# A change to a kernel

A Trainium2 kernel in raw Bass. Each change is traced through the code before it is run; then its result is given, and at the end why.

## The inputs

The reference program's inputs, by name, type and shape:

~~~text
x: float32 [4, 512, 512]
ctx_1024: float32 [4, 512, 256]
L0_attn_wq: float32 [512, 512]
L0_attn_wk: float32 [512, 512]
L0_attn_wv: float32 [512, 512]
L0_attn_wo: float32 [512, 512]
L0_attn_fq1_w: float32 [32, 32]
L0_attn_fq1_b: float32 [32]
L0_attn_fq2_w: float32 [32, 32]
L0_attn_fq2_b: float32 [32]
L0_attn_fk1_w: float32 [32, 32]
L0_attn_fk1_b: float32 [32]
L0_attn_fk2_w: float32 [32, 32]
L0_attn_fk2_b: float32 [32]
L0_attn_norm_w: float32 [32]
L0_xattn_in_proj_w: float32 [512, 256]
L0_xattn_conv_w: float32 [512, 1, 4]
L0_xattn_conv_b: float32 [512]
L0_xattn_x_proj_w: float32 [48, 512]
L0_xattn_dt_proj_w: float32 [512, 16]
L0_xattn_dt_proj_b: float32 [512]
L0_xattn_A_log: float32 [512, 16]
L0_xattn_D: float32 [512]
L0_ffn_gate_w: float32 [2048, 512]
L0_ffn_gate_b: float32 [2048]
L0_ffn_val_w: float32 [2048, 512]
L0_ffn_val_b: float32 [2048]
L0_ffn_out_w: float32 [512, 2048]
L0_ffn_out_b: float32 [512]
~~~

## The kernel

This version passes the check below. Parts that the changes do not touch are left out, as marked.

~~~python
from contextlib import ExitStack
import concourse.bass as bass
from concourse import mybir
fp32 = mybir.dt.float32
bf16 = mybir.dt.bfloat16
fp8 = mybir.dt.float8e4
ALU = mybir.AluOpType
ACT = mybir.ActivationFunctionType
AX = mybir.AxisListType
P = 128
BATCH, L, D = 4, 512, 512
CTX = 256
# ... lines 13 to 15 left out
TT = L // P
# ... lines 17 to 20 left out
HID = 2048
HC = HID // 512
# ... lines 23 to 34 left out
class Signal:
    def __init__(self, ctx, nc, name, per_row):
        self.sem = ctx.enter_context(nc.semaphore(name))
        self.per_row = per_row
    def at(self, b, n=None):
        return self.sem, b * self.per_row + (self.per_row if n is None else n)
class Banks:
# ... lines 42 to 69 left out
    def drained_at(self, *key):
        k, r = self.place[key]
        return self.drained_sem[k], r + 1
# ... lines 73 to 110 left out
def ffn_products(f, b):
    out = []
    for t in range(TT):
        for c in range(HC):
            out += [(f, "G", t, c), (f, "V", t, c)]
            if t == TT - 1 and b is not None and b + 1 < BATCH:
# ... lines 117 to 119 left out
            if b is not None and t == 0 and c == HC - 1:
                out += [(b, "ms", 0)]
        if t:
            out += [(f, "O", t - 1)]
    return out
def last_products(f):
    out = [((f, "wo", 0), (0,)), ((f, "ms", GROUPS - 1), (3,))] + [((f, "wo", t), (t,)) for t in range(1, TT)]
    row = [(f, "yT", t) for t in range(TT)] + [(f, "xqT", 0), (f, "rT", 0)]
    for t in range(TT):
        for c in range(HC):
# ... lines 130 to 134 left out
        if t:
            row += [(f, "O", t - 1)]
    row += [(f, "hT", TT - 1, j) for j in range(HC)] + [(f, "O", TT - 1)]
    return out + [(key, (0, 1, 2, 3, 4)) for key in row]
def all_products():
# ... lines 140 to 147 left out
    for b in range(1, BATCH + 1):
# ... lines 149 to 160 left out
        out += on(every, [(f, "yT", t) for t in range(TT)])
# ... lines 162 to 166 left out
        held = row.index((f, "G", *HEAD_NORM_AT)) + 4
# ... lines 168 to 173 left out
        out += on(every, [(f, "O", TT - 1)])
# ... lines 175 to 285 left out
    at, n = [], first
# ... lines 287 to 297 left out
def units_at(b, point):
    return () if b is None else UNIT_AT[b].get(point, ())
def spreads_at(b, point):
    return () if b is None else SPREAD_AT[b].get(point, ())
def decays_at(b, point):
    return () if b is None else DECAY_AT[b].get(point, ())
# ... lines 304 to 308 left out
def decoder_layer(nc, x, ctxT, wqT, wkT, wvT, woT, fmaps, fbias, normw, inT, convw, convb, xpT, dtpT, dtb, alog,
                  dskip, wffn, ffbias, outb, ident, ident16, id96, causal, headones, out, parts):
    ctx = ExitStack()
    with ctx:
# ... lines 313 to 361 left out
        X2 = sb("X2", [P, TT, D])
# ... lines 363 to 365 left out
        CT = X1[:, 0:CTX // P, :]
# ... lines 367 to 404 left out
        XROWS = [part(2560, 2048).rearrange("p (t d) -> p t d", t=TT)] + [X2] * (BATCH - 1)
# ... lines 406 to 411 left out
        halves = [X2[:, 2 * i:2 * i + 2, :].rearrange("p a b -> p (a b)") for i in range(2)]
# ... lines 413 to 441 left out
        R = Banks(ctx, nc, "bank", 5, all_products())
# ... lines 443 to 454 left out
        ctx_loaded = signal("ctx_loaded", 16)
        out_stored = signal("out_stored", 16 * TT)
# ... lines 457 to 506 left out
        def _(sp):
            def context(b):
                sp.dma_start(CT, ctxT[b].rearrange("(k p) t -> p k t", p=P)).then_inc(ctx_loaded.sem, 16)
            def c_row(u):
                b, _, n = unit(u)
                if u % UNITS == 0:
                    sp.wait_ge(*c_stored.at(b))
                if u >= 2:
                    sp.wait_ge(*hc_done.at(0, u - 1))
                sp.dma_start(CROW[u % 2][:, :], c_rows[b, n].partition_broadcast(P)).then_inc(c_loaded[u % 2].sem, 16)
            def store_c(b):
                sp.wait_ge(*R.drained_at(b, "xdbl"))
                sp.dma_start(c_rows[b], XBC[N:2 * N, :]).then_inc(c_stored.sem, 16)
            def load_abs(i):
                if i >= len(ABS_STAGE):
                    sp.wait_ge(abs_done, i - len(ABS_STAGE) + 1)
                sp.dma_start(ABS_STAGE[i % len(ABS_STAGE)], wffn[i]).then_inc(w_abs[i % len(ABS_STAGE)], 16)
            def load_tern(j):
                before = [m for m in range(j) if tern_buffer(m) == tern_buffer(j)]
                if before:
                    sp.wait_ge(tern_done, before[-1] + 1)
                else:
                    sp.wait_ge(abs_done, WCH)
                sp.dma_start(TERN_STAGE[tern_buffer(j)], wffn[j]).then_inc(w_tern[tern_buffer(j)], 16)
            def residual_rows(b):
                if b + 1 < BATCH:
                    sp.wait_ge(*sp_step.at(b + 1, 6))
                else:
                    sp.wait_ge(*R.drained_at(b, "k2", 1))
                sp.dma_start(X1[:, :, :], x[b].rearrange("(t p) d -> p t d", p=P)).then_inc(x_loaded.sem, 16)
            def norm_rows(b):
                if b == 1:
                    sp.wait_ge(tern_done, WCH)
                else:
                    sp.wait_ge(*out_stored.at(b - 2))
                sp.dma_start(XROWS[b][:, :, :], x[b].rearrange("(t p) d -> p t d", p=P)).then_inc(xb_loaded.sem, 16)
            def result_rows(f, t):
                sp.wait_ge(*R.drained_at(f, "O", t))
                sp.dma_start(out[f, t * P:(t + 1) * P, :], X2[:, t, :]).then_inc(out_stored.sem, 16)
            context(0)
            sp.dma_start(WIN[:, :, :], inT.rearrange("(k p) n -> p k n", p=P)).then_inc(w_xin, 16)
            for dst, src in ((CW[:, :, :], convw), (CB[:, :], convb)):
                sp.dma_start(dst, src).then_inc(w_conv, 16)
            for dst, src in ((ACOL[:, :, :], alog), (WXP[:, :, :], xpT.rearrange("(k p) n -> p k n", p=P)),
                             (WDT, dtpT), (DTB[:, :], dtb), (DSK[:, :], dskip), (ID96[:, :], id96)):
                sp.dma_start(dst, src).then_inc(w_in, 16)
            sp.dma_start(XROWS[0], x[0].rearrange("(t p) d -> p t d", p=P)).then_inc(xb_loaded.sem, 16)
            for dst, src in ((IDF[:, :], ident), (IDB[:, :], ident16), (CAUSAL[:, :], causal),
                             (HONES[:, :], headones), (FM[:, :, :], fmaps),
                             (FB[:, :], fbias), (NW[:, :], normw), (OUTB[:, :], outb.partition_broadcast(P)),
                             (BIAS[:, :], ffbias)):
                sp.dma_start(dst, src).then_inc(w_misc, 16)
            for dst, src in ((WQ, wqT), (WK, wkT), (WV, wvT), (WO, woT)):
                sp.dma_start(dst[:, :, :], src.rearrange("(k p) n -> p k n", p=P)).then_inc(w_attn, 16)
            for i in range(len(ABS_STAGE)):
                load_abs(i)
            store_c(0)
            c_row(0)
            c_row(1)
            sp.wait_ge(*sp_step.at(0, 3))
            context(1)
            sp.wait_ge(bias_parts, 7)
            for j in range(3):
                sp.dma_start(parts[j].rearrange("g (p n) -> (g p) n", p=64), BPART[:, j, :])\
                  .then_inc(parts_stored, 16)
            sp.wait_ge(parts_stored, 16 * 3)
            for g in range(2):
                for i in range(3):
                    sp.dma_start(BROW[64 * g + 3 * i:64 * g + 3 * i + 3, :], parts[:, g, :]).then_inc(brow_loaded, 16)
            for j in range(UNITS):
                if j + 2 == UNITS:
                    store_c(1)
                c_row(j + 2)
                for i in abs_at(j):
                    if i + len(ABS_STAGE) < WCH:
                        load_abs(i + len(ABS_STAGE))
                if j == 14:
                    for m in range(4):
                        load_tern(m)
                for m in tern_at(j):
                    if m + 4 < WCH:
                        load_tern(m + 4)
            residual_rows(0)
            norm_rows(1)
# ... lines 591 to 604 stand in the diff
                    if b * UNITS + j + 2 < TOTAL:
                        c_row(b * UNITS + j + 2)
                if b + 1 < BATCH:
                    residual_rows(b)
            for t in range(TT):
                result_rows(BATCH - 1, t)
            sp.wait_ge(*out_stored.at(BATCH - 1))
        @block.tensor
        def _(pe):
            def product(key, terms, ready=()):
                R.begin(*key)
                for r in (R.free_at(*key), *ready):
                    pe.wait_ge(*r)
                for n, (o, lhs, rhs, start) in enumerate(terms):
                    last = pe.matmul(o, lhs, rhs, start=start, stop=n == len(terms) - 1)
                last.then_inc(R.full(*key), 1)
            def over_k(o, pairs):
                return [(o, lhs, rhs, n == 0) for n, (lhs, rhs) in enumerate(pairs)]
            def xin(b, e):
                key = (b, "xin", e)
                product(key, over_k(R.bank(*key)[:, :], [(WIN[:, k, e * P:(e + 1) * P], CT[:, k, :])
                                                         for k in range(CTX // P)]),
                        [ctx_loaded.at(b)])
            def xdbl(b):
                key = (b, "xdbl")
                product(key, over_k(R.bank(*key)[0:2 * N + RANK, :], [(WXP[:, k, :], U[:, k, :]) for k in range(KT)]),
                        [u_ready.at(b)])
            def step_size(b, e):
                key = (b, "dt", e)
                product(key, over_k(R.bank(*key)[:, :], [(WDT[:, e * P:(e + 1) * P], XBC[2 * N:, :])]),
                        [R.drained_at(b, "xdbl")])
            def transposes(key, source, ready):
                o = R.bank(*key)
                R.begin(*key)
                for r in (R.free_at(*key), *ready):
                    pe.wait_ge(*r)
                for i in range(KT):
                    last = pe.transpose(o[:, i * P:(i + 1) * P], source(i), IDF[:, :])
                last.then_inc(R.full(*key), 1)
            def normed_T(b, k):
                transposes((b, "xnT", k), lambda t: XROWS[b][:, t, k * P:(k + 1) * P], [xn_ready.at(b)])
            def qk(b, name, g):
                w, key = {"q": WQ, "k": WK}[name], (b, name, g)
                product(key, over_k(R.bank(*key)[:, :],
                                    [(w[:, k, g * P:(g + 1) * P], XNT[:, k, :]) for k in range(KT)]),
                        R.all_drained_at(*((b, "xnT", k) for k in range(KT))))
            def v(b, g):
                key = (b, "v", g)
                o = R.bank(*key)
                R.begin(*key)
                pe.wait_ge(*R.free_at(*key))
                for t in range(TT):
                    for k in range(KT):
                        last = pe.matmul(o[:, t * P:(t + 1) * P], XNT[:, k, t * P:(t + 1) * P],
                                         WV[:, k, g * P:(g + 1) * P], start=k == 0, stop=k == KT - 1)
                last.then_inc(R.full(*key), 1)
            def feature(b, i, g):
                key = (b, ("q1", "q2", "k1", "k2")[i], g)
                of = "qk"[i // 2]
                product(key, over_k(R.bank(*key)[:, :], [(FM[:, i, :], homes(b, g)[of])]), [R.drained_at(b, of, g)])
            def keys_T(b, g):
                transposes((b, "kfT", g), lambda c: homes(b, g)["kf"][:, c * P:(c + 1) * P], [R.drained_at(b, "k2", g)])
            def kv(b, g):
                key, at = (b, "kv", g), homes(b, g)
                o = R.bank(*key)
                R.begin(*key)
                for r in (R.free_at(*key), R.drained_at(b, "kfT", g), R.drained_at(b, "v", g)):
                    pe.wait_ge(*r)
                for c in range(TT - 1):
                    last = pe.matmul(o[:, c * P:(c + 1) * P], at["kfn"][:, c, :], at["v"][:, c, :],
                                     start=True, stop=True)
                last.then_inc(R.full(*key), 1)
            def scores(b, g, pair):
                heads, at = (2 * pair, 2 * pair + 1), homes(b, g)
                for h in heads:
                    R.begin(b, "S", g, h)
                for r in R.all_drained_at((b, "k2", g)):
                    pe.wait_ge(*r)
                for h in heads:
                    pe.wait_ge(*R.free_at(b, "S", g, h))
# ... lines 685 to 692 left out
            def attend(b, g, pair):
# ... lines 694 to 703 left out
                for h in heads:
                    pe.wait_ge(*R.drained_at(b, "S", g, h))
# ... lines 706 to 716 left out
            def project(b, t):
                key = (b, "wo", t)
                product(key, over_k(R.bank(*key)[:, :],
                                    [(OT[:, k, t * P:(t + 1) * P], WO[:, k, :]) for k in range(KT)]),
                        [R.drained_at(b, "o", GROUPS - 1)])
            def project_first(b, t):
                key = (b, "wo", t)
                R.begin(*key)
                for r in (R.free_at(*key), R.drained_at(b, "o", GROUPS - 2)):
# ... lines 726 to 729 left out
            def project_last(b, t):
                key = (b, "wo", t)
                pe.wait_ge(*R.drained_at(b, "o", GROUPS - 1))
                pe.matmul(R.bank(*key)[:, :], OT[:, KT - 1, t * P:(t + 1) * P], WO[:, KT - 1, :], start=False, stop=True,
                          skip_group_check=True).then_inc(R.full(*key), 1)
            def mixer_T_blocks(b):
                for t in range(TT):
                    R.begin(b, "yT", t)
                    pe.wait_ge(*R.free_at(b, "yT", t))
                for e in range(KT):
                    pe.wait_ge(*yg_ready.at(b, e + 1))
                    for t in range(TT):
                        last = pe.transpose(R.bank(b, "yT", t)[:, e * P:(e + 1) * P], Z[:, e, t * P:(t + 1) * P],
                                            IDF[:, :])
                        if e == KT - 1:
                            last.then_inc(R.full(b, "yT", t), 1)
# ... lines 746 to 753 left out
            def mixer_T(b, t):
                transposes((b, "yT", t), lambda e: Z[:, e, t * P:(t + 1) * P], [yg_ready.at(b)])
# ... lines 756 to 804 left out
            def down(f, t):
                key = (f, "O", t)
                o = R.bank(*key)[:, :]
                R.begin(*key)
                for r in (*R.all_drained_at(*((f, "hT", t, j) for j in range(HC))), R.free_at(*key)):
# ... lines 810 to 873 left out
            def step(b, f):
                new = b is not None
                front = new and b + 1 < BATCH
                mean_square(f, GROUPS - 1)
                if new:
# ... lines 879 to 886 left out
                if new:
# ... lines 888 to 900 left out
                if new:
# ... lines 902 to 906 left out
                if new:
# ... lines 908 to 915 left out
                if new:
# ... lines 917 to 919 left out
                for t in range(TT):
                    for c in range(HC):
                        up(f, t, c)
                        if t == TT - 1 and front:
# ... lines 924 to 927 left out
                        if new and t == 0 and c == HC - 1:
# ... lines 929 to 935 left out
                if front:
# ... lines 937 to 940 left out
                if new:
                    v(b, 1)
                down(f, TT - 1)
                if new:
                    attention(b)
            def last_row(f):
# ... lines 947 to 961 left out
                for t in range(TT):
                    for c in range(HC):
# ... lines 964 to 971 left out
                for j in range(HC):
# ... lines 973 to 980 left out
        def _(act):
# ... lines 982 to 990 left out
            def silu_u(b, e):
                act.wait_ge(*R.drained_at(b, "xin", e))
# ... lines 993 to 1015 left out
            def decay(u):
# ... lines 1017 to 1020 left out
                elif decay_before[u] is not None:
# ... lines 1022 to 1060 left out
                act.wait_ge(*R.full_at(b, "o", g))
                act.activation(OT[:, g, :], R.bank(b, "o", g)[:, :], ACT.Square).then_inc(sq_ready.sem, 1)
            def rms(b, g):
                key = (b, "ms", g)
                act.wait_ge(*R.full_at(*key))
                act.activation(OT[:, g, :], R.bank(*key)[:, :], ACT.Ln, bias=EPSC[:, :], scale=1.0 / DK)\
                   .then_inc(R.drained(*key), 1)
                act.wait_ge(*R.drained_at(*key))
                act.activation(OT[:, g, :], OT[:, g, :], ACT.Exp, scale=-0.5).then_inc(rms_ready.sem, 1)
            def gate_z(b, t):
                act.wait_ge(*nmr_step.at(b, t + 1 if b + 1 == BATCH else 1))
                act.activation(Z[:, t, :], X1[:, t, :], ACT.Silu, bias=NMR[:, t:t + 1],
                               scale=RSTD[1][:, t:t + 1]).then_inc(sz_ready.sem, 1)
            def rows_T(f):
                key = (f, "rT")
                drain(key, RT[:, :, :].rearrange("p t r -> p (t r)"), R.bank(*key)[:, :].bitcast(bf16)[:, 0:TT * P])
                for k in range(KT):
                    integers((f, "xqT", k), XQT[:, k, :])
            def rstd_tiles(f, i, lo, hi):
                n = 1 if lo == 0 else 2
                act.wait_ge(*ln_stats[i].at(f, 2 * hi))
                act.activation(LNV[1][:, lo:hi], MV[1][:, lo:hi, 1], ACT.Ln, bias=EPSC[:, :]).then_inc(ln_log[i].sem, 1)
                act.wait_ge(*ln_log[i].at(f, n))
                act.activation(RSTD[1][:, lo:hi], LNV[1][:, lo:hi], ACT.Exp, scale=-0.5).then_inc(ln_rstd[i].sem, 1)
            def round_tile(f, t):
                act.wait_ge(*q_step.at(f, 8 * t + 4))
                act.activation(OT[:, t, :], OT[:, t, :], ACT.Identity, bias=MAGICC[:, :], scale=SXQ[:, t:t + 1])\
                   .then_inc(xr_ready.sem, 1)
                key = (f, "xqT", t)
                act.wait_ge(*R.full_at(*key))
                act.activation(XQT[:, :, t * P:(t + 1) * P], R.bank(*key)[:, :].rearrange("p (k q) -> p k q", k=KT),
                               ACT.Identity, bias=MAGICN[:, :]).then_inc(R.drained(*key), 1)
                key = (f, "rT", t)
                drain(key, RT[:, t, :], R.bank(*key)[:, :].bitcast(bf16)[:, 0:P])
            def integers(key, dst):
                act.wait_ge(*R.full_at(*key))
                act.activation(dst, R.bank(*key)[:, :], ACT.Identity, bias=MAGICN[:, :])\
                   .then_inc(R.drained(*key), 1)
            def hidden_T(f, t, j):
                quarter = HK // HC
                integers((f, "hT", t, j), HT[:, j * quarter:(j + 1) * quarter, :].rearrange("p k t -> p (k t)"))
            def gate(f, t, c):
                n = t * HC + c
                act.wait_ge(*R.full_at(f, "G", t, c))
                if n >= 2:
                    act.wait_ge(*R.drained_at(f, "V", (n - 2) // HC, (n - 2) % HC))
                act.activation(G[n % 2], R.bank(f, "G", t, c)[:, :], ACT.Silu, scale=SDQ[:, 0, t:t + 1])\
                   .then_inc(R.drained(f, "G", t, c), 1)
            def round_rows(f):
                act.wait_ge(*q_step.at(f, 4))
                for t in range(TT):
                    act.activation(OT[:, t, :], OT[:, t, :], ACT.Identity, bias=MAGICC[:, :], scale=SXQ[:, t:t + 1])\
                       .then_inc(xr_ready.sem, 1)
            def round_hidden(f, t):
                act.wait_ge(*h_step.at(f, 6 * (t + 1)))
                for half in range(2):
                    h = hidden_half(t, half)
                    act.activation(h, h, ACT.Identity, bias=MAGICC[:, :], scale=HAM[:, 3, t:t + 1])\
                       .then_inc(hr_ready.sem, 1)
            def ternary(j):
                act.wait_ge(tern_scaled, j + 1)
                if j >= 16:
                    act.wait_ge(tern_done, j - 1)
                act.activation(W8[:, j, :], TERN_STAGE[tern_buffer(j)], ACT.Sign, bias=MAGICN[:, :],
                               saturate=False).then_inc(tern_done, 1)
            def ternary_scaled(j):
                src, w = TERN_STAGE[tern_buffer(j)], j // WPC
                loads = sum(tern_buffer(m) == tern_buffer(j) for m in range(j + 1))
                if j == 0:
                    act.wait_ge(gam_step, 3)
                act.wait_ge(w_tern[tern_buffer(j)], 16 * loads)
                act.activation(src, src, ACT.Identity, bias=MAGICC[:, :], scale=GAI[:, w:w + 1]).then_inc(tern_scaled, 1)
            def abs_sums(i):
                act.wait_ge(w_abs[i % len(ABS_STAGE)], 16 * (i // len(ABS_STAGE) + 1))
                act.wait_ge(abs_done, i)
                stage = ABS_STAGE[i % len(ABS_STAGE)]
                act.activation(stage, stage, ACT.Abs, accum_out=ABS[:, i:i + 1])\
                   .then_inc(abs_done, 1)
            def exp_and_log():
                act.preload_act_table_set("natural_log_exp_and_others")
# ... lines 1141 to 1146 stand in the diff
                if not b and not g:
                    act.wait_ge(*sp_step.at(0, 6))
                drain((b, name, g), homes(b, g)[name], R.bank(b, name, g)[:, :])
            def x_proj(b):
                drain((b, "xdbl"), XBC[:, :], R.bank(b, "xdbl")[0:2 * N + RANK, :])
            def attention(b, f):
                for g in range(first_group(b), GROUPS):
                    more = g + 1 < GROUPS
                    first_factor(b, g, 0)
                    decays(b, "a", g, 0)
                    first_factor(b, g, 1)
                    if g > first_group(b):
                        square(b, g - 1)
                    decays(b, "a", g, 1)
                    if more:
                        projection(b, g + 1, "q")
                    if g > first_group(b):
                        rms(b, g - 1)
                    if b + 1 < BATCH and g == 2:
                        step_size(b + 1, 0)
                        step_size(b + 1, 1)
# ... lines 1168 to 1178 stand in the diff
                    decays(b, "a", g, 5)
                    if more:
                        values(b, g + 1)
                    decays(b, "a", g, 6)
                square(b, GROUPS - 1)
                if b and b + 1 < BATCH:
                    rstd(b + 1, 0)
            def first_row():
                tap(0, 0)
                tap(0, 1)
                tap(0, 2)
                silu_u(0, 0)
                tap(0, 3)
                for e in range(1, KT):
                    silu_u(0, e)
                exp_and_log()
                act.wait_ge(w_in, W_IN)
                act.activation(ACOL[:, :, :], ACOL[:, :, :], ACT.Exp).then_inc(setup_a, 1)
                x_proj(0)
                for e in range(2):
                    step_size(0, e)
                    logs(0, e)
                rstd(0, 0)
                for e in range(2, KT):
                    step_size(0, e)
                    logs(0, e)
                act.wait_ge(setup_v, SETUP_V - 3)
                decay(0)
                decay(1)
                skip_term(0, 0)
                normed_columns(0)
                skip_term(0, 1)
                decays(0, "r", 0)
                act.wait_ge(setup_v, SETUP_V)
                projection(0, 0, "q")
                projection(0, 0, "k")
                decays(0, "r", 1)
                values(0, 0)
                decays(0, "r", 2)
                for e in range(KT):
                    tap(1, e)
                decays(0, "r", 3)
                for e in range(KT):
                    silu_u(1, e)
                exp_and_log()
                skip_term(1, 0)
                x_proj(1)
                attention(0, None)
                ternary(WCH - 1)
            def step(b, f):
                new = b is not None
                front = new and b + 1 < BATCH
                rms(f, GROUPS - 1)
                if new:
                    decays(b, "r", 0)
                    for e in (2, 3):
                        step_size(b, e)
                    if b > 1:
                        normed_columns(b)
                    decays(b, "r", 1)
                    for e in (2, 3):
                        logs(b, e)
                    decays(b, "r", 2)
                rstd(f, 1)
                for t in range(TT):
                    gate_z(f, t)
                exp_and_log()
                if b == 1:
                    rstd(b, 0)
                decays(b, "r", 3)
                if b == 1:
                    normed_columns(b)
                if new:
                    projection(b, 0, "q")
                    projection(b, 0, "k")
                    values(b, 0)
                decays(b, "r", 4)
                if new:
                    first_factor(b, 0, 0)
# ... lines 1258 to 1263 stand in the diff
                if new:
                    projection(b, 1, "q")
                if new:
                    skip_term(b, 1)
                else:
                    act.preload_act_table_set("silu_and_others")
                round_rows(f)
                decays(b, "r", 7)
                rows_T(f)
                if new:
                    projection(b, 1, "k")
                    square(b, 0)
                decays(b, "r", 8)
                if new:
                    decays(b, "q")
                    act.preload_act_table_set("silu_and_others")
                for t in range(TT):
                    for c in range(HC):
                        gate(f, t, c)
                        if t == TT - 1 and front:
                            tap(b + 1, c)
                        if t and c >= 2:
                            for j in quarters(c - 2):
                                hidden_T(f, t - 1, j)
                        if t == TT - 1 and front and c:
# ... lines 1289 to 1294 stand in the diff
                            rms(b, 0)
                        decays(b, "x", t)
                        act.preload_act_table_set("silu_and_others")
                if new:
                    round_hidden(f, TT - 1)
                if front:
                    silu_u(b + 1, KT - 1)
                    skip_term(b + 1, 0)
                if new:
                    exp_and_log()
                    decays(b, "e")
                for j in quarters(0):
                    hidden_T(f, TT - 1, j)
                if front:
                    x_proj(b + 1)
                for j in quarters(1):
                    hidden_T(f, TT - 1, j)
                if new:
                    values(b, 1)
                    attention(b, f)
            def last_row(f):
                decays(BATCH, "t", 0)
                rms(f, GROUPS - 1)
                decays(BATCH, "t", 1)
                rstd_tiles(f, 1, 0, TT - 1)
                decays(BATCH, "t", 2)
                act.preload_act_table_set("silu_and_others")
                for t in range(TT - 1):
                    gate_z(f, t)
                exp_and_log()
                rstd_tiles(f, 1, TT - 1, TT)
                act.preload_act_table_set("silu_and_others")
                gate_z(f, TT - 1)
                exp_and_log()
                rstd_tiles(f, 2, 0, 1)
                round_tile(f, 0)
                rstd_tiles(f, 2, 1, TT)
                act.preload_act_table_set("silu_and_others")
                for t in range(TT):
                    for c in range(HC):
                        gate(f, t, c)
                        if c == 1 and t + 1 < TT:
                            round_tile(f, t + 1)
                        if t and c >= 2:
                            for j in quarters(c - 2):
                                hidden_T(f, t - 1, j)
                for j in range(HC):
                    hidden_T(f, TT - 1, j)
            act.preload_act_table_set("silu_and_others")
            act.wait_ge(setup_v, 5)
            act.wait_ge(w_conv, W_CONV)
            first_row()
            for b in range(1, BATCH):
                step(b, b - 1)
            last_row(BATCH - 1)
        @block.gpsimd
        def _(pool):
            def bias(f):
                pool.wait_ge(*xn2_ready.at(f))
                pool.tensor_tensor(X2[:, :, :], X2[:, :, :], OUTB[:, :].unsqueeze(1).broadcast_to([P, TT, D]),
                                   ALU.add).then_inc(bias_added.sem, 1)
            def outputs_c(u):
                pool.wait_ge(*scan_done.at(0, u + 1))
                pool.wait_ge(*c_loaded[u % 2].at(0, 16 * (u // 2 + 1)))
                w = W[u % 4][:, :, :]
                pool.tensor_tensor(w, w, CROW[u % 2][:, :].unsqueeze(1).broadcast_to([P, 2, L]), ALU.mult)\
                    .then_inc(hc_done.sem, 1)
                b, h, n = unit(u)
                pool.wait_ge(*hc_done.at(0, u + 1))
                if n == 0:
                    pool.wait_ge(*y_init.at(b, 2 * h + 2))
                if u:
                    pool.wait_ge(*y_summed.at(0, 16 * u))
                pool.dma_start(ACC[accumulator(u)][:, :, :], w, accum_op=ALU.add).then_inc(y_summed.sem, 16)
            def step_inputs(b, e):
                pool.wait_ge(*dt_ready.at(b, e + 1))
                pool.wait_ge(*u_ready.at(b, e + 1))
                pool.tensor_tensor(DU[:, e, :], DT[:, e, :], U[:, e, :], ALU.mult).then_inc(du_ready.sem, 1)
            for e in range(KT):
                step_inputs(0, e)
# ... lines 1375 to 1387 left out
        def _(dve):
# ... lines 1389 to 1451 left out
            def split(b):
                bc = BC3[b % 2]
                dve.wait_ge(*R.drained_at(b, "xdbl"))
# ... lines 1455 to 1464 left out
            def softplus(b, e):
# ... lines 1466 to 1473 left out
                dve.wait_ge(*R.drained_at(b, "dt", e))
# ... lines 1475 to 1503 left out
            def feature(b, g, i):
# ... lines 1505 to 1507 left out
                dve.wait_ge(*R.drained_at(b, one, g))
                dve.scalar_tensor_tensor(dst, R.bank(b, two, g)[:, :], FB[:, bias:bias + 1], t, ALU.add, ALU.mult)\
                   .then_inc(R.drained(b, two, g), 1)
            def states(b, g):
# ... lines 1512 to 1516 left out
                dve.wait_ge(*R.drained_at(b, "kv", g))
# ... lines 1518 to 1544 left out
            def tile_scales(f, t):
                at = slice(t, t + 1)
                dve.tensor_scalar(OT[:, t, :], X2[:, t, :], MV[1][:, t, 0:1], RSTD[1][:, at], ALU.subtract, ALU.mult)\
# ... lines 1548 to 1590 left out
                    dve.tensor_scalar(RSC[:, :, i], SXQ[:, :], GAI[:, i:i + 1], None, ALU.mult)\
                       .then_inc(q_step.sem, 1)
            def scale_parts(f):
                def times3(a):
                    return a.unsqueeze(3).broadcast_to([P, TT, 2, 3])
                dve.wait_ge(*q_step.at(f))
                dve.tensor_copy(RP[:, :, :, 0:3], times3(RSC[:, :, :])).then_inc(rp_step.sem, 1)
                dve.wait_ge(*rp_step.at(f, 1))
                dve.tensor_tensor(RS2[:, :, :], RSC[:, :, :], RP[:, :, :, 0], ALU.subtract).then_inc(rp_step.sem, 1)
                dve.wait_ge(*rp_step.at(f, 2))
                dve.tensor_copy(RP[:, :, :, 3:6], times3(RS2[:, :, :])).then_inc(rp_step.sem, 1)
                dve.wait_ge(*rp_step.at(f, 3))
                dve.tensor_tensor(RS3[:, :, :], RS2[:, :, :], RP[:, :, :, 3], ALU.subtract).then_inc(rp_step.sem, 1)
                dve.wait_ge(*rp_step.at(f, 4))
                dve.tensor_copy(RP[:, :, :, 6:9], times3(RS3[:, :, :])).then_inc(rp_step.sem, 1)
            def gated(f, t, c):
                dve.wait_ge(*R.full_at(f, "V", t, c))
                dve.wait_ge(*R.drained_at(f, "G", t, c))
                if t and c == 2:
                    dve.wait_ge(*R.full_at(f, "hT", t - 1, 0))
                    dve.wait_ge(*R.full_at(f, "hT", t - 1, 1))
                h = hidden_half(t, c // 2)[:, (c % 2) * 512:(c % 2) * 512 + 512]
                dve.scalar_tensor_tensor(h, R.bank(f, "V", t, c)[:, :],
                                         SDQ[:, 1, t:t + 1], G[(t * HC + c) % 2], ALU.mult, ALU.mult)\
                   .then_inc(R.drained(f, "V", t, c), 1)
            def largest(f, t, half):
                for r in R.all_drained_at((f, "V", t, 2 * half), (f, "V", t, 2 * half + 1)):
                    dve.wait_ge(*r)
                dve.tensor_reduce(HAM[:, 4 * half, t:t + 1], hidden_half(t, half), AX.X, ALU.max,
                                  apply_absolute_value=True).then_inc(h_step.sem, 1)
            def hidden_scales(f, t):
                s = 6 * t
                largest(f, t, 1)
                dve.wait_ge(*h_step.at(f, s + 2))
                dve.tensor_scalar(HAM[:, 1, t:t + 1], HAM[:, 0, t:t + 1], HAM[:, 4, t:t + 1], 1e-5, ALU.max, ALU.max)\
                   .then_inc(h_step.sem, 1)
                dve.wait_ge(*h_step.at(f, s + 3))
                dve.reciprocal(HAM[:, 2, t:t + 1], HAM[:, 1, t:t + 1]).then_inc(h_step.sem, 1)
                dve.tensor_scalar(SHO[:, t:t + 1], HAM[:, 1, t:t + 1], GA127[:, 2:3], None, ALU.mult)\
                   .then_inc(h_step.sem, 1)
                dve.wait_ge(*h_step.at(f, s + 5))
                dve.tensor_scalar(HAM[:, 3, t:t + 1], HAM[:, 2, t:t + 1], 127.0, None, ALU.mult)\
                   .then_inc(h_step.sem, 1)
            def round_hidden(f, t):
                dve.wait_ge(*h_step.at(f, 6 * (t + 1)))
                for half in range(2):
                    h = hidden_half(t, half)
                    dve.tensor_scalar(h, h, HAM[:, 3, t:t + 1], MAGIC, ALU.mult, ALU.add).then_inc(hr_ready.sem, 1)
            def result(f, t):
                dve.wait_ge(*R.full_at(f, "O", t))
                if t == 0:
                    dve.wait_ge(*bias_added.at(f))
                dve.scalar_tensor_tensor(X2[:, t, :], R.bank(f, "O", t)[:, :], SHO[:, t:t + 1], X2[:, t, :],
                                         ALU.mult, ALU.add).then_inc(R.drained(f, "O", t), 1)
            def absolute_sums():
                dve.wait_ge(abs_done, WCH)
                dve.tensor_reduce(ASUM[:, :], ABS[:, :].rearrange("p (w c) -> p w c", w=3), AX.X, ALU.add)\
                   .then_inc(gam_step, 1)
            def ternary_scales():
                dve.wait_ge(*R.full_at(0, "gsum"))
                dve.tensor_scalar(GAM[:, :], R.bank(0, "gsum")[:, 0:3], 1.0 / (HID * D), 1e-5, ALU.mult, ALU.max)\
                   .then_inc(R.drained(0, "gsum"), 1)
                dve.wait_ge(*R.drained_at(0, "gsum"))
                dve.reciprocal(GAI[:, :], GAM[:, :]).then_inc(gam_step, 1)
                dve.tensor_scalar(GA127[:, :], GAM[:, :], 1.0 / 127, None, ALU.mult).then_inc(gam_step, 1)
                dve.wait_ge(gam_step, 3)
            def residual(f, t):
                dve.wait_ge(*R.full_at(f, "wo", t))
                if t == 0:
                    dve.wait_ge(*x_loaded.at(f))
                dve.tensor_tensor(X1[:, t, :], R.bank(f, "wo", t)[:, :], X1[:, t, :], ALU.add)\
                   .then_inc(R.drained(f, "wo", t), 1)
            def gate_shift(f):
                dve.wait_ge(*ln_rstd[1].at(f))
                dve.scalar_tensor_tensor(NMR[:, :], MV[1][:, :, 0], -1.0, RSTD[1][:, :], ALU.mult, ALU.mult)\
                   .then_inc(nmr_step.sem, 1)
            def gate_mixer(f):
                dve.wait_ge(*sz_ready.at(f))
                dve.wait_ge(*y_summed.at(f))
                for h in range(2):
                    dve.tensor_tensor(Z[:, 2 * h:2 * h + 2, :], ACC[(2 * f + h) % 3][:, :, :], Z[:, 2 * h:2 * h + 2, :],
                                      ALU.mult).then_inc(yg_ready.sem, 1)
            def add_mixer(f, t):
                dve.wait_ge(*R.full_at(f, "yT", t))
                dve.tensor_tensor(X2[:, t, :], R.bank(f, "yT", t)[:, :], X1[:, t, :], ALU.add)\
                   .then_inc(R.drained(f, "yT", t), 1)
            def rows_norm(b):
                dve.wait_ge(*xb_loaded.at(b))
                for t in range(TT):
                    sums(b, 0, XROWS[b], t)
                aggregate(b, 0)
            def attention(b, f=None):
                for g in range(first_group(b), GROUPS):
                    if g == 1 and f is not None:
                        units(b, "s", 0)
                        result(f, TT - 2)
                        units(b, "s", 1)
                        result(f, TT - 1)
                    feature(b, g, 0)
                    units(b, "a", g, 0)
                    feature(b, g, 1)
                    units(b, "a", g, 1)
                    units(b, "a", g, 2)
                    masked(b, g, 0)
                    if g == 1 and f is not None and b + 1 < BATCH:
                        split(b + 1)
                    if g > first_group(b):
                        head_norm(b, g - 1)
                    units(b, "a", g, 3)
                    states(b, g)
                    masked(b, g, 1)
                    units(b, "a", g, 4)
                    masked(b, g, 2)
                    if b + 1 < BATCH and g == 2:
                        softplus(b + 1, 0)
                    units(b, "a", g, 5)
                    masked(b, g, 3)
                    if b + 1 < BATCH and g == 2:
                        softplus(b + 1, 1)
                    if b and b + 1 < BATCH and g == GROUPS - 1:
                        rows_norm(b + 1)
                    units(b, "a", g, 6)
            def first_row(setup_step):
                conv(0, 0)
                conv(0, 1)
                conv(0, 2)
                conv(0, 3)
                split_biases()
                rows_norm(0)
                dve.wait_ge(setup_a, 1)
                setup_step(dve.tensor_scalar(ACOL[:, :, :], ACOL[:, :, :], -1.0, None, ALU.mult), False)
                split(0)
                softplus(0, 0)
                softplus(0, 1)
                normed(0, 0, XROWS[0], xn_ready)
                units(0, "r", 0)
                softplus(0, 2)
                softplus(0, 3)
                more_setup(setup_step)
                units(0, "r", 1)
                units(0, "r", 2)
                for e in range(KT):
                    conv(1, e)
                units(0, "r", 3)
                split(1)
                attention(0)
            def step(b, f):
                new = b is not None
                front = new and b + 1 < BATCH
                if new and b > 1:
                    normed(b, 0, XROWS[b], xn_ready)
                units(b, "r", 0)
                head_norm(f, GROUPS - 1)
                units(b, "r", 1)
                residual(f, 0)
                residual(f, 1)
                units(b, "r", 2)
                residual(f, 2)
                residual(f, 3)
                for t in range(TT):
                    dve.wait_ge(*R.drained_at(f, "wo", t))
                    sums(f, 1, X1, t)
                aggregate(f, 1)
                if b == 1:
                    rows_norm(b)
                if new:
# ... lines 1757 to 1761 left out
                if new:
# ... lines 1763 to 1766 left out
                for t in range(TT):
                    add_mixer(f, t)
                    if t:
                        dve.wait_ge(*R.drained_at(f, "yT", t - 1))
                        sums(f, 2, X2, t - 1)
                dve.wait_ge(*R.drained_at(f, "yT", TT - 1))
                sums(f, 2, X2, TT - 1)
                aggregate(f, 2)
                if new:
                    feature(b, 0, 0)
                    feature(b, 0, 1)
                normed(f, 2, X2, xn2_ready)
# ... lines 1779 to 1781 left out
                if new:
# ... lines 1783 to 1786 left out
                if new:
# ... lines 1788 to 1790 left out
                if new:
# ... lines 1792 to 1794 left out
                for t in range(TT):
                    for c in range(HC):
                        gated(f, t, c)
                        if new and (t, c) == HEAD_NORM_AT:
                            head_norm(b, 0)
                        if c == 0 and new and t >= 2:
# ... lines 1801 to 1803 left out
                        if t == TT - 1 and front:
                            conv(b + 1, c)
                        if c < HC - 1:
                            units(b, "f", t, c)
                    hidden_scales(f, t)
                    units(b, "f", t, HC - 1)
                    if not new:
# ... lines 1811 to 1813 left out
                if new:
# ... lines 1815 to 1817 left out
            def last_row(f):
# ... lines 1819 to 1821 left out
                for t in range(TT):
                    residual(f, t)
                    dve.wait_ge(*R.drained_at(f, "wo", t))
# ... lines 1825 to 1837 left out
                dve.wait_ge(*R.drained_at(f, "yT", 0))
                tile_stats(f, 2, X2, 0)
                dve.wait_ge(*ln_rstd[2].at(f, 1))
                tile_scales(f, 0)
                for t in range(1, TT):
                    add_mixer(f, t)
                    dve.wait_ge(*R.drained_at(f, "yT", t))
                    tile_stats(f, 2, X2, t)
                dve.wait_ge(*ln_rstd[2].at(f, 2))
                tile_scales(f, 1)
                for t in range(TT):
                    for c in range(HC):
# ... lines 1850 to 1864 left out
def kernel(**inputs):
# ... lines 1866 to 1870 left out
    at = {k[8:]: v for k, v in a.items() if k.startswith("L0_attn_")}
# ... lines 1872 to 1883 left out
    rows = dict(
        x=a["x"], ctxT=a["ctx_1024"].transpose(0, 2, 1), wqT=at["wq"].T, wkT=at["wk"].T, wvT=at["wv"].T,
# ... lines 1886 to 1908 left out
~~~

## The check

Each version is built for the chip and then run in the instruction-level simulator with its race detector on. The run must end, and the outputs must be finite and agree with the reference within bounds. A version can fail by a data race, a semaphore race, a deadlock, NaN or inf, wrong values, a read of memory that it has not written, or a refusal by the build. The simulator fills memory that was never written with NaN and refuses most reads of bytes that still belong to an earlier tile.

## Change 1, to the kernel above

~~~diff
--- before.py
+++ after.py
@@ -591,14 +591,8 @@
             for b in range(1, BATCH):
                 f = b - 1
                 for j in range(UNITS):
-                    if j == 10:
-                        if b + 1 < BATCH:
-                            sp.wait_ge(*R.drained_at(f, "yT", TT - 1))
-                            context(b + 1)
                     if j == 24 and b + 1 == BATCH:
                         residual_rows(b)
-                    if j in (13, 15, 18, 20):
-                        result_rows(f, (13, 15, 18, 20).index(j))
                     if b + 1 < BATCH and j == 24:
                         store_c(b + 1)
                         norm_rows(b + 1)
@@ -1141,6 +1135,12 @@
             def normed_columns(b):
                 for k in range(KT):
                     drain((b, "xnT", k), XNT[:, k, :], R.bank(b, "xnT", k)[:, :])
+            def context(b):
+                act.wait_ge(*R.drained_at(b - 2, "yT", TT - 1))
+                act.dma_start(CT, ctxT[b].rearrange("(k p) t -> p k t", p=P)).then_inc(ctx_loaded.sem, 16)
+            def result_rows(f, t):
+                act.wait_ge(*R.drained_at(f, "O", t))
+                act.dma_start(out[f, t * P:(t + 1) * P, :], X2[:, t, :]).then_inc(out_stored.sem, 16)
             def projection(b, g, name):
                 if g and g == first_group(b):
                     act.wait_ge(*R.drained_at(b - 1, "yT", TT - 1))
@@ -1168,11 +1168,14 @@
                     decays(b, "a", g, 2)
                     if g == 1 and f is not None:
                         act.wait_ge(*R.full_at(f, "O", TT - 1))
+                        result_rows(f, TT - 2)
                     keys_rows(b, g)
                     if b + 1 < BATCH and g == 2:
                         logs(b + 1, 0)
                         logs(b + 1, 1)
                     decays(b, "a", g, 3)
+                    if g == 1 and f is not None:
+                        result_rows(f, TT - 1)
                     decays(b, "a", g, 4)
                     if more:
                         projection(b, g + 1, "k")
@@ -1258,6 +1261,8 @@
                     first_factor(b, 0, 1)
                 decays(b, "r", 5)
                 rstd(f, 2)
+                if front:
+                    context(b + 1)
                 if new:
                     keys_rows(b, 0)
                 decays(b, "r", 6)
@@ -1289,6 +1294,8 @@
                             silu_u(b + 1, c - 1)
                         if new and t and c == 1:
                             round_hidden(f, t - 1)
+                        if new and t >= 2 and c == HC - 1:
+                            result_rows(f, t - 2)
                     if decays_at(b, ("x", t)) or new and t == 0:
                         exp_and_log()
                         if t == 0:
~~~

### Trace

1. The diff, hunk by hunk.
 - SP row loop: drops `context(b + 1)` at j = 10 with its `yT` wait, and four `result_rows(f, ...)` at j = 13, 15, 18, 20 with their `O` waits.
 - ACT helpers: new `context` (writes CT, increments `ctx_loaded`) and `result_rows` (reads X2, writes `out`, increments `out_stored`).
 - ACT attention: tile 2 is stored before `keys_rows(b, 1)`, tile 3 after `decays(b, "a", 1, 3)`.
 - ACT step: `context(b + 1)` after `rstd(f, 2)` if `front`.
 - ACT up-projection loop: `result_rows(f, t - 2)` at t = 2 and 3, c = 3.

2. Do the moved calls cover the same set? Rows b = 1, 2, 3 have f = 0, 1, 2. The loop gives tiles 0 and 1. Attention gives tiles 2 and 3 at g == 1. `attention(0, None)` is excluded by `f is not None`. The body of `first_group` is left out. However, step itself does group 0 of a row b >= 1 (`projection(b, 0, "q")`, `square(b, 0)`), and `projection(b, 1, "q")` also precedes attention. The g == 1 pass thus exists in attention, as DVE's own `if g == 1 and f is not None` needs it for `result(f, TT - 1)`. Row 3's stores stay on SP. The total is 12 on ACT plus 4 on SP, or 16 × 16 = 256, equal to `out_stored.at(3)` = 3·64 + 64.

3. Index of the context wait: `context(b + 1)` in step(1, 0) is `context(2)`, which waits for `drained_at(0, "yT", 3)`. Step(2, 1) gives `context(3)` and row 1. These are f in both cases, as in the removed block. Step(3, 2) has `front` false, so no row 4 is read from `ctxT`.

4. CT is X1[:, 0:2, :]. Could the earlier load overwrite X1 while it is still read? Its late readers are `gate_z` on ACT and `add_mixer` on DVE. The wait on `yT` 3 is met by the last `add_mixer`, which follows tiles 0 to 2 on DVE's FIFO. `gate_z` feeds `sz_ready`, which `gate_mixer` awaits before Z is transposed into `yT`. Both readers have therefore finished. `rstd(f, 2)` stands before the load and uses statistics taken from X2.

5. The other side of CT: `xin(b + 1)` on PE waits for `ctx_loaded.at(b + 1)`, 48 for row 2 and 64 for row 3. A later writer of X1 is `residual_rows(b)` on SP, behind `sp_step.at(b + 1, 6)`; those step sizes descend from `xdbl`, u and `xin`, so CT has been read by then.

6. `ctx_loaded` now has increments from two queues. Can they mix? Contexts 0 and 1 take it to 32. Context 2 is issued after row 0's `yT`, whose residual rows were loaded behind `sp_step.at(1, 6)`, hence after `xin(1)` used the 32. Context 3 needs row 1's `yT`, behind `residual_rows(1)` and `sp_step.at(2, 6)`, hence after the 48 was used. Only one context load is in flight at a time.

7. Can ACT block for ever on tiles 0 and 1? At t = 2, c = 3, n = 11, `gate(f, 2, 3)` already waits for V of n − 2 = 9, tile (2, 1), to be drained. PE lists O 0 after the products of t = 1 and O 1 after t = 2. DVE's lines 1801 to 1803 under `if c == 0 and new and t >= 2` are left out; the position matches `result(f, t - 2)`, since attention does only tiles 2 and 3. Given that, `result(f, 0)` precedes `gated(f, 2, 1)`, already awaited.

8. Tiles 2 and 3: DVE performs `result(f, 2)` and `result(f, 3)` before `feature(b, 1, 0)`. The next ACT action after the new wait is `keys_rows(b, 1)`. It needs `kfT`, whose transposes await `R.drained_at(b, "k2", g)`, written by a DVE feature after both results. ACT thus already had to wait for DVE to pass these results, with no decay issued between. The tile 2 wait adds no new edge of a cycle, and the tile 3 wait is already met.

9. SP at j = 24 stops in `norm_rows(b + 1)` on `out_stored.at(b - 1)`, 64 for b = 1, and so holds back `c_row(b * UNITS + 26)`. Might ACT need unit 26's C row before storing tile 3? Units up to 25 have their rows issued. The ACT work newly ahead of tile 3's store includes `decays(b, "a", 1, 0)` to `(…, 3)`. The unit tables and most of `decay` are left out, so their exact numbers cannot be formed. The former store of tile 3 stood at j = 20, and two more attention groups follow for the remaining units; W has four slots, so scans may run some units past 25. No printed line makes a cycle.

10. X2 reuse. For b = 1, `norm_rows(2)` overwrites X2 only at 64, which needs all four row-0 stores. For b = 2, `norm_rows(3)` awaits 128. Row 1's stores cannot start before X2 was refilled, so no later increment can replace an earlier one. Each count is a full total.

11. Row 2's stores are different: no `norm_rows(4)` awaits 192, and `add_mixer(3, t)` writes X2 in last_row. Was the former protection only the SP queue, with `residual_rows(3)` behind the stores? The skill's DMA page says completion is not FIFO per issuing engine, so queue position would not have protected it before either. A wait for 192 would belong in last_row's lines 1825 to 1837, which are left out. If it is there, its increments are all ACT's, and SP's row-3 stores follow `add_mixer(3)`.

12. Operands and neighbours: both new transfers are plain copies, DRAM to SBUF and SBUF to DRAM, same dtype. The DMA page allows plain copies issued from ACT. Each increments by 16; the store is preceded by a wait on its producer's completion, the CT load by a wait on `add_mixer`, the last reader of X1. No neighbouring ACT instruction writes CT or X2.

13. Waits removed from SP: `yT` 3 and the four `O` drains. `norm_rows` still learns of the O drains through `out_stored`. `residual_rows(3)` keeps `drained_at(b, "k2", 1)`, which DVE reaches after row 2's `add_mixer`. `c_row` keeps its own `hc_done` wait, so earlier issue does not touch a CROW in use.

14. No printed line yields a fault. The riskiest access is the earlier CT write over X1, closed by `act.wait_ge(*R.drained_at(b - 2, "yT", TT - 1))`. The residual doubts are row 2's stores against `add_mixer(3)`, and the unit pacing at j = 24. The forecast is a pass.

Verdict before the run: it passes the check (chance of passing: 82 in 100).

### Result

The version failed with a data race.

~~~text
RaceCondition: Single-core race (core 0)
WRITE(X2) without proper synchronization with prior op READ(X2) that updates out_stored to 144, but this WRITE only waited on out_stored >= 128. The prior op is SDMA packets on HWDGE queue of Activation (qActDynamicHW) engines 0,1,2,3,4,5,6,7,8,9,10,11,12,13,14,15 (#10 on engine 0).
Prior Instruction I-6101 : ACT DMACopy wait:S[bank2_drained]>=93 out=[dt.float32@out_dram_set+524288:[[512, 128], [1, 512]]] in=[dt.float32@X2_set:[[2048, 128], [1, 512]]] queue=qActDynamicHW mode=Copy oob_is_err=True cce_op=AluOpType.bypass single_packet=False ant_dge_precooked=True  update:S[out_stored]+=16
Current Instruction I-9623 : DVE TensorTensor wait:S[bank4_full]>=54 out=[dt.float32@X2_set:[[2048, 128], [1, 512]]] in=[dt.float32@bank4_set:[[512, 128], [1, 512]], dt.float32@X1_set:[[2048, 128], [1, 512]]] op=AluOpType.add  update:S[bank4_drained]++1
~~~

## Trying a fix

The message pairs the ACT store of row 2, tile 0 (524288 = 2·512·512, raising `out_stored` to 128 + 16 = 144) with a DVE add of bank4 and X1 into X2, which is `add_mixer(3, 0)`. DVE inherits only 128, from `norm_rows(3)`. Step 11 names the pair, but wrongly denies the old protection. On SP, `residual_rows(3)` at j == 24 followed row 2's stores in the same rings; there a later write comes after earlier reads, so `x_loaded.at(3)` covered those reads. The change's `act.dma_start(out[f, ...], X2[:, t, :])` moved them to other rings. The repair needs all of rows 0 to 2, `out_stored.at(2)` = 2·64 + 64 = 192, before the first overwrite. Waiting in `add_mixer` keeps the stores on ACT and SP's queue free. Rows 2 and 3 entering X2 have `norm_rows`' waits.

~~~diff
--- before.py
+++ after.py
@@ -1679,4 +1679,6 @@
                                       ALU.mult).then_inc(yg_ready.sem, 1)
             def add_mixer(f, t):
+                if t == 0 and f + 1 == BATCH:
+                    dve.wait_ge(*out_stored.at(f - 1))
                 dve.wait_ge(*R.full_at(f, "yT", t))
                 dve.tensor_tensor(X2[:, t, :], R.bank(f, "yT", t)[:, :], X1[:, t, :], ALU.add)\
~~~

DVE's queue puts every later `add_mixer(3, t)` behind the wait for 192, which counts all twelve ACT stores. SP's row 3 increments need `O` drains that follow this wait, so they cannot fill its count. ACT issues the stores in `attention(3, 2)`, before its `last_row`, so no cycle appears. The simulation already reached last_row past both `norm_rows` waits. The remaining risk is a later fault in last_row that the first one hid, which seems small. Chance of passing: 90 in 100.

The patched version passed the check.

The pass confirms that the wait for 192 removes the reported race and uncovers no deadlock; the patched version was not run on a chip. The patch cures the fault. It keeps the whole change. The call `add_mixer(f, 0)` of DVE's `last_row` stands in left-out lines; that it comes before the printed calls for t = 1 to 3 rests on the order of those lines, and the message shows its add running. "ACT issues the stores in `attention(3, 2)`" is half false: tiles 0 and 1 are issued in the up-projection loop of `step(3, 2)`.

## Why change 1 failed

The DMA page of the Trainium skill supplies the rule: on one queue of one engine, a later descriptor's completion means that earlier ones have finished reading, though not writing. Before the change, the residual load that DVE awaited gave this order, since stores and load each span 128 partitions and use all 16 engines. On a chip nothing printed orders the store's read before the overwrite, so row 2's output could be corrupted; not run.

The trace in hindsight. Step 11 found the exact pair, row 2's stores against `add_mixer(3, t)`, then let it go. It said queue position "would not have protected it before either", citing that completion is not FIFO per issuing engine. The page's example for that sentence is a later transfer on fewer engines. The hazard here is a write after a read, for which the order within a ring does hold.

Step 11 then supposed that a wait for 192 might exist elsewhere. The printed `add_mixer` has none, and the old kernel had no need of one. Step 13 listed only the explicit waits removed from SP and kept `residual_rows(3)` for its `k2` wait, missing what its load's completion carried. Step 14 left this pair among the residual doubts and called the CT write over X1 the riskiest access, which it was not. Its "No printed line yields a fault" is false: the moved stores and the printed `add_mixer` are the two sides of the race. The pacing doubt of step 9 did not stop the patched version, which passed.

To carry over. When a store moves to another DMA queue, check whether a later transfer on the old queue, using every DMA engine that the store used and completed before the source is overwritten, was what showed the store's read to be finished. If it was, each such reuse of the buffer needs another order after that read, for example a wait on the store's full semaphore total.
